# Reworking how the common down-projection LoRA is merged into the transposed `wo` weights in the first-step prologue, with new group order, banks and waits

A Trainium2 kernel in raw Bass, reviewed for correctness before it was run.

## The reference

~~~python
import numpy as np
import jax
import jax.numpy as jnp
def _softmax(x, axis=-1):
    return jax.nn.softmax(x, axis=axis)
def _gelu(x):
    return jax.nn.gelu(x, approximate=True)
def _silu(x):
    return jax.nn.silu(x)
def _sigmoid(x):
    return jax.nn.sigmoid(x)
def _layernorm(x, axis=-1, eps=1e-05):
    m = jnp.mean(x, axis=axis, keepdims=True)
    v = jnp.var(x, axis=axis, keepdims=True)
    return (x - m) / jnp.sqrt(v + eps)
def _scatter_add(tgt, idx, src, axis=0):
    return tgt.at[idx].add(src)
def _segment_sum(src, seg, n):
    return jax.ops.segment_sum(src, seg, n)
kernel_name = 'mk_cond_resid_d1_seqx_r4_6250b3'
def setup_inputs(seed: int=0):
    np.random.seed(seed)
    _w = jnp.asarray
    def _rec_inputs():
        import jax
        import jax.numpy as jnp
        _rk = jax.random.key(seed)
        x = -0.0003929 + 0.9999 * jax.random.normal(jax.random.fold_in(_rk, 1), (8, 256, 256), jnp.float32)
        _lenS = 256 - jax.random.randint(jax.random.fold_in(_rk, 7), (8,), 0, max(1, 256 // 4) + 1, jnp.int32)
        _lenS2 = 256 - jax.random.randint(jax.random.fold_in(_rk, 8), (8,), 0, max(1, 256 // 4) + 1, jnp.int32)
        itok_B_0_7 = jax.random.randint(jax.random.fold_in(_rk, 11), (8,), 0, 8, jnp.int32)
        return (x, itok_B_0_7)
    x, itok_B_0_7 = _rec_inputs()
    def _L0_cond_setup():
        import jax, jax.numpy as jnp
        import numpy as np
        B, S, D, F = (32, 128, 256, 1024)
        R_COMMON, R_DOMAIN, E = (16, 16, 8)
        ALPHA = 2.0
        def _expert_lora(x, expert_ids, Wa, Wb):
            Ab = Wa[expert_ids]
            Bb = Wb[expert_ids]
            low = jnp.einsum('bsd,brd->bsr', x, Ab)
            return ALPHA * jnp.einsum('bsr,bor->bso', low, Bb)
        key = jax.random.key(seed)
        ks = jax.random.split(key, 12)
        sd = lambda k, shape: jax.random.normal(k, shape, dtype=jnp.float32) * (1.0 / np.sqrt(shape[-1]))
        return {'hidden_states': jax.random.normal(ks[0], (B, S, D), dtype=jnp.float32), 'expert_ids': jax.random.randint(ks[1], (B,), 0, E, dtype=jnp.int32), 'wi': sd(ks[2], (F, D)), 'wo': sd(ks[3], (D, F)), 'common_wi_a': sd(ks[4], (R_COMMON, D)), 'common_wi_b': sd(ks[5], (F, R_COMMON)), 'common_wo_a': sd(ks[6], (R_COMMON, F)), 'common_wo_b': sd(ks[7], (D, R_COMMON)), 'experts_wi_a': sd(ks[8], (E, R_DOMAIN, D)), 'experts_wi_b': sd(ks[9], (F, R_DOMAIN)) * jnp.ones((E, 1, 1)) * 0.0 + sd(ks[9], (E, F, R_DOMAIN)), 'experts_wo_a': sd(ks[10], (E, R_DOMAIN, F)), 'experts_wo_b': sd(ks[11], (E, D, R_DOMAIN))}
    _L0_cond_all = _L0_cond_setup()
    _L0_cond_in = {k: v for k, v in _L0_cond_all.items() if k in ('wi', 'wo', 'common_wi_a', 'common_wi_b', 'common_wo_a', 'common_wo_b', 'experts_wi_a', 'experts_wi_b', 'experts_wo_a', 'experts_wo_b')}
    del _L0_cond_all
    return {'x': x, 'itok_B_0_7': itok_B_0_7, 'L0_cond_wi': _L0_cond_in['wi'], 'L0_cond_wo': _L0_cond_in['wo'], 'L0_cond_common_wi_a': _L0_cond_in['common_wi_a'], 'L0_cond_common_wi_b': _L0_cond_in['common_wi_b'], 'L0_cond_common_wo_a': _L0_cond_in['common_wo_a'], 'L0_cond_common_wo_b': _L0_cond_in['common_wo_b'], 'L0_cond_experts_wi_a': _L0_cond_in['experts_wi_a'], 'L0_cond_experts_wi_b': _L0_cond_in['experts_wi_b'], 'L0_cond_experts_wo_a': _L0_cond_in['experts_wo_a'], 'L0_cond_experts_wo_b': _L0_cond_in['experts_wo_b']}
def reference(x, itok_B_0_7, L0_cond_wi, L0_cond_wo, L0_cond_common_wi_a, L0_cond_common_wi_b, L0_cond_common_wo_a, L0_cond_common_wo_b, L0_cond_experts_wi_a, L0_cond_experts_wi_b, L0_cond_experts_wo_a, L0_cond_experts_wo_b):
    import jax
    import jax.numpy as jnp
    def _L0_cond_ref(hidden_states, expert_ids, wi, wo, common_wi_a, common_wi_b, common_wo_a, common_wo_b, experts_wi_a, experts_wi_b, experts_wo_a, experts_wo_b):
        import jax, jax.numpy as jnp
        import numpy as np
        B, S, D, F = (32, 128, 256, 1024)
        R_COMMON, R_DOMAIN, E = (16, 16, 8)
        ALPHA = 2.0
        def _expert_lora(x, expert_ids, Wa, Wb):
            Ab = Wa[expert_ids]
            Bb = Wb[expert_ids]
            low = jnp.einsum('bsd,brd->bsr', x, Ab)
            return ALPHA * jnp.einsum('bsr,bor->bso', low, Bb)
        x = hidden_states
        hidden_i = jnp.einsum('bsd,fd->bsf', x, wi)
        hidden_i += ALPHA * jnp.einsum('bsr,fr->bsf', jnp.einsum('bsd,rd->bsr', x, common_wi_a), common_wi_b)
        hidden_i += _expert_lora(x, expert_ids, experts_wi_a, experts_wi_b)
        hidden_i = jax.nn.relu(hidden_i)
        hidden_o = jnp.einsum('bsf,df->bsd', hidden_i, wo)
        hidden_o += ALPHA * jnp.einsum('bsr,dr->bsd', jnp.einsum('bsf,rf->bsr', hidden_i, common_wo_a), common_wo_b)
        hidden_o += _expert_lora(hidden_i, expert_ids, experts_wo_a, experts_wo_b)
        return hidden_o
    x = x + _L0_cond_ref(x, itok_B_0_7, L0_cond_wi, L0_cond_wo, L0_cond_common_wi_a, L0_cond_common_wi_b, L0_cond_common_wo_a, L0_cond_common_wo_b, L0_cond_experts_wi_a, L0_cond_experts_wi_b, L0_cond_experts_wo_a, L0_cond_experts_wo_b)
    return x
_drawn_inputs = setup_inputs
def setup_inputs(seed=0):
    import zlib
    import numpy as np
    out = dict(_drawn_inputs(seed))
    spreads = {}
    factors = {}
    for name, (base, spread) in spreads.items():
        noise = np.random.default_rng([zlib.crc32(name.encode()), seed]).standard_normal(out[name].shape)
        drawn = base * np.exp(spread * noise) if base else spread * noise
        out[name] = jnp.asarray(drawn.astype(out[name].dtype))
    for name, factor in factors.items():
        out[name] = (out[name] * factor).astype(out[name].dtype)
    return out
~~~

## The kernel before

This version passed the check below.

~~~python
from contextlib import ExitStack
import concourse.bass as bass
from concourse import mybir
F32 = mybir.dt.float32
F32R = mybir.dt.float32r
I32 = mybir.dt.int32
ALU = mybir.AluOpType
ACT = mybir.ActivationFunctionType
HI, LO = 0, 1
ALPHA = 2.0
def conditional_ffn(nc, x, ids, wi, wo, c_wi_a, c_wi_b, c_wo_a, c_wo_b, e_wi_a, e_wi_b, e_wo_a, e_wo_b, out):
    P = 128
    B, S, D = x.shape
    F = wi.shape[0]
    E, R, _ = e_wi_a.shape
    KD = D // P
    MF = F // P
    PAIR = 2
    T = PAIR * S
    TT = T // P
    STEPS = B // PAIR
    ER = E * R
    BLK = 2 * R
    KL = 3 * R
    WIN = D + R
    WC = R + D + R
    BANK = 512
    WARM_UP = 16
    PB = BANK // P
    assert ER == P and T == BANK and STEPS * PAIR == B and 4 * BLK == P and 2 * R == 32
    B_PART, B_LO, LOW_LO = [HI, LO, HI, HI], BLK, 2 * BLK
    BO_PART, BO_LO, TL_LO = [LO, HI, HI], 0, 2 * R
    WIN_AT = [0, R]
    OUT_AT = [R, 0]
    RANK_AT = [0, D]
    xv = x.rearrange("b s d -> (b s) d").rearrange("(q t p) d -> q p t d", p=P, t=TT)
    ov = out.rearrange("b s d -> (b s) d").rearrange("(q t p) d -> q t p d", p=P, t=TT)
    bi_parts = nc.dram_tensor("bi_parts", [2, ER, F], F32, kind="Internal").ap()
    bo_parts = nc.dram_tensor("bo_parts", [2, ER, D], F32, kind="Internal").ap()
    with ExitStack() as ctx:
        def sb(name, shape, dt=F32):
            return ctx.enter_context(nc.sbuf_tensor(name, shape, dt))
        def sem(name):
            return ctx.enter_context(nc.semaphore(name))
        bank_h = [ctx.enter_context(nc.psum_tensor(f"bank_h{i}", [P, BANK], F32)) for i in range(4)]
        bank_o = [ctx.enter_context(nc.psum_tensor(f"bank_o{i}", [P, BANK], F32)) for i in range(2)]
        bank_x = [ctx.enter_context(nc.psum_tensor(f"bank_x{i}", [P, BANK], F32)) for i in range(2)]
        out_bank = [bank_h[0], bank_h[1], bank_o[0], bank_o[1]]
        tl_bank = [bank_h[2], bank_h[3], bank_h[2], bank_h[3]]
        ident = sb("ident", [P, P])
        warm = sb("warm", [P, 2])
        idt = sb("idt", [1, B], I32)
        wi_nat = sb("wi_nat", [P, MF, D])
        wo_nat = sb("wo_nat", [P, KD, F])
        ai_nat = sb("ai_nat", [ER, D])
        aic_nat = sb("aic_nat", [R, D])
        ao_nat = sb("ao_nat", [ER, F])
        aoc_nat = sb("aoc_nat", [KL, F])
        bi_raw = sb("bi_raw", [P, E, MF * R])
        bi_nat = sb("bi_nat", [P, MF, ER])
        bic_nat = sb("bic_nat", [P, MF, R])
        bo_raw = sb("bo_raw", [P, E, KD * R])
        bo_nat = sb("bo_nat", [P, KD, ER])
        boc_nat = sb("boc_nat", [P, KD, R])
        bi0_raw = sb("bi0_raw", [P, PAIR, MF, R])
        bi0_nat = sb("bi0_nat", [P, PAIR, MF, P])
        bo0_raw = sb("bo0_raw", [P, PAIR, KD, R])
        bo0_nat = sb("bo0_nat", [P, PAIR, KD, KL])
        boc0_nat = sb("boc0_nat", [P, KD, KL])
        wiT = [sb(f"wiT{s}", [P, KD, F], F32R) for s in (HI, LO)]
        aiT = [sb(f"aiT{s}", [P, KD * ER + KD * R], F32R) for s in (HI, LO)]
        aoT = [sb(f"aoT{s}", [P, MF, ER], F32R) for s in (HI, LO)]
        biT = [sb(f"biT{s}", [ER, F], F32R) for s in (HI, LO)]
        boT = [sb(f"boT{s}", [ER, D], F32R) for s in (HI, LO)]
        aoc_stack = sb("aoc_stack", [KL, F], F32R)
        boc_stack = sb("boc_stack", [KL, D], F32R)
        wcat = [sb(f"wcat{s}", [P, MF, WC], F32R) for s in (HI, LO)]
        ai_stack = sb("ai_stack", [P, PAIR, KD, P], F32R)
        bi_stack = sb("bi_stack", [P, PAIR, F], F32R)
        bo_stack = sb("bo_stack", [KL, PAIR, D], F32R)
        x_nat = sb("x_nat", [P, TT, D])
        x_res = sb("x_res", [P, TT, D])
        xT = [sb(f"xT{s}", [P, KD, T], F32R) for s in (HI, LO)]
        low_stack = sb("low_stack", [P, T], F32R)
        hid = [sb(f"hid{s}", [P, MF, T], F32R) for s in (HI, LO)]
        lo_sb = [sb(f"lo_sb{i}", [P, P // R, R]) for i in range(2)]
        lo_stack = [sb(f"lo_stack{i}", [KL, P], F32R) for i in range(2)]
        o_sb = sb("o_sb", [P, TT, D])
        ids_in, x_in = sem("ids_in"), sem("x_in")
        wi_in = [sem(f"wi_in{i}") for i in range(2)]
        wo_in, ai_in, ao_in, bi_in, bo_in = (sem(n) for n in ("wo_in", "ai_in", "ao_in", "bi_in", "bo_in"))
        bi0_in = [sem(f"bi0_in{b}") for b in range(PAIR)]
        bo0_in, bic_in, boc_in, aoc_in = (sem(n) for n in ("bo0_in", "bic_in", "boc_in", "aoc_in"))
        ident_zero, ident_ready = sem("ident_zero"), sem("ident_ready")
        nat_ready, bi0_common = sem("nat_ready"), sem("bi0_common")
        bi0_expert = [sem(f"bi0_expert{b}") for b in range(PAIR)]
        warm_ready = sem("warm_ready")
        wt_done, wt_hi, wt_out = sem("wt_done"), sem("wt_hi"), sem("wt_out")
        aoc_hi, aoc_lo = sem("aoc_hi"), sem("aoc_lo")
        common_ready = sem("common_ready")
        parts_out = sem("parts_out")
        ai_ready, ao_ready = sem("ai_ready"), [sem(f"ao_ready{b}") for b in range(PAIR)]
        bi_loaded, bo_loaded = sem("bi_loaded"), [sem(f"bo_loaded{b}") for b in range(PAIR)]
        res_ready = sem("res_ready")
        xt_done, xt_hi, xt_lo = sem("xt_done"), sem("xt_hi"), sem("xt_lo")
        low_done, low_hi, low_lo = sem("low_done"), sem("low_hi"), sem("low_lo")
        up_done, hid_hi, hid_lo = sem("up_done"), sem("hid_hi"), sem("hid_lo")
        main_done, lo_copied = sem("main_done"), sem("lo_copied")
        tl_done, tl_hi, tl_lo = sem("tl_done"), sem("tl_hi"), sem("tl_lo")
        fin_done, added, stored = sem("fin_done"), sem("added"), sem("stored")
        def group(name, bank, wait, tiles=(), products=(), hi=(), lo=(), add=()):
            return dict(name=name, bank=bank, wait=wait, tiles=tiles, products=products, hi=hi, lo=lo, add=add)
        def scatter(ap, n, at=0):
            def view(t):
                return t.rearrange("n (p j) -> n j p", j=n)[:, at:at + PB, :]
            return view(ap)
        def g_wi(k, half, bank):
            tiles = [(bank[:, i * P:(i + 1) * P], wi_nat[:, half * PB + i, k * P:(k + 1) * P]) for i in range(PB)]
            to = [wiT[s][:, k, half * BANK:(half + 1) * BANK] for s in (HI, LO)]
            return group(f"wi{k}{half}", bank, [(wi_in[half], 16)], tiles, hi=[(to[HI], bank[:, :], None)],
                         lo=[(to[LO], bank[:, :], to[HI], None)])
        def g_ai(bank):
            n = KD * ER + KD * R
            tiles = [(bank[:, k * ER:(k + 1) * ER], ai_nat[:, k * P:(k + 1) * P]) for k in range(KD)]
            tiles += [(bank[:, KD * ER + k * R:KD * ER + (k + 1) * R], aic_nat[:, k * P:(k + 1) * P]) for k in range(KD)]
            return group("ai", bank, [(ai_in, 32)], tiles, hi=[(aiT[HI][:, :], bank[:, 0:n], None)],
                         lo=[(aiT[LO][:, :], bank[:, 0:n], aiT[HI][:, :], None)])
        def g_bi0(b, half, bank):
            tiles = [(bank[:, i * P:(i + 1) * P], bi0_nat[:, b, half * PB + i, :]) for i in range(PB)]
            def rows(ap, at, n):
                return scatter(ap[at:at + n, b, :], MF, half * PB)
            src = bank[:, :].rearrange("n (j p) -> n j p", p=P)
            return group(f"bi0{b}{half}", bank, [(bi0_expert[b], 1), (bi0_common, b + 1)], tiles, hi=[(rows(bi_stack, 0, P), src, None)],
                         lo=[(rows(bi_stack, B_LO, BLK), src[B_LO:B_LO + BLK], rows(bi_stack, B_LO, BLK), None)])
        def columns_pk(ap):
            return ap.rearrange("n (p k) -> n k p", k=KD)
        def g_bo0(bank):
            tiles = [(bank[0:KL, (b * KD + k) * P:(b * KD + k + 1) * P], bo0_nat[:, b, k, :])
                     for b in range(PAIR) for k in range(KD)]
            hi, lo = [], []
            for b in range(PAIR):
                src = bank[0:KL, b * KD * P:(b + 1) * KD * P].rearrange("n (k p) -> n k p", p=P)
                lo_rows = columns_pk(bo_stack[BO_LO:BO_LO + R, b, :])
                hi.append((columns_pk(bo_stack[:, b, :]), src, None))
                lo.append((lo_rows, src[BO_LO:BO_LO + R], lo_rows, None))
            return group("bo0", bank, [(nat_ready, 1)], tiles, hi=hi, lo=lo)
        def g_boc(bank):
            tiles = [(bank[0:KL, k * P:(k + 1) * P], boc0_nat[:, k, :]) for k in range(KD)]
            src = bank[0:KL, 0:KD * P].rearrange("n (k p) -> n k p", p=P)
            lo_rows = columns_pk(boc_stack[BO_LO:BO_LO + R, :])
            return group("boc", bank, [(nat_ready, 1)], tiles, hi=[(columns_pk(boc_stack[:, :]), src, ALPHA)],
                         lo=[(lo_rows, src[BO_LO:BO_LO + R], lo_rows, ALPHA)])
        def g_fold(k, half, bank):
            f = slice(half * BANK, (half + 1) * BANK)
            wait = [(aoc_lo, 1), (wt_out, OUT["boc"])] if (k, half) == (0, 0) else []
            return group(f"fold{k}{half}", bank, wait,
                         products=[(bank[:, :], boc_stack[:, k * P:(k + 1) * P], aoc_stack[:, f])],
                         add=[(wo_nat[:, k, f], bank[:, :])])
        def g_wo(i, bank):
            tiles = [(bank[:, (jj * KD + k) * P:(jj * KD + k + 1) * P], wo_nat[:, k, (2 * i + jj) * P:(2 * i + jj + 1) * P])
                     for jj in range(2) for k in range(KD)]
            to = [wcat[s][:, 2 * i:2 * i + 2, R:R + D] for s in (HI, LO)]
            src = bank[:, :].rearrange("p (j d) -> p j d", d=D)
            return group(f"wo{i}", bank, [(wt_out, OUT["fold11"])] if i == 0 else [], tiles,
                         hi=[(to[HI], src, None)], lo=[(to[LO], src, to[HI], None)])
        def g_ao(half, bank):
            tiles = [(bank[:, i * ER:(i + 1) * ER], ao_nat[:, (half * PB + i) * P:(half * PB + i + 1) * P]) for i in range(PB)]
            to = [aoT[s][:, half * PB:(half + 1) * PB, :] for s in (HI, LO)]
            src = bank[:, :].rearrange("p (j n) -> p j n", n=ER)
            return group(f"ao{half}", bank, [(ao_in, 16)], tiles, hi=[(to[HI], src, None)],
                         lo=[(to[LO], src, to[HI], None)])
        def g_bi(half, bank):
            tiles = [(bank[:, i * P:(i + 1) * P], bi_nat[:, half * PB + i, :]) for i in range(PB)]
            src = bank[:, :].rearrange("n (j p) -> n j p", p=P)
            to = [scatter(biT[s][:, :], MF, half * PB) for s in (HI, LO)]
            return group(f"bi{half}", bank, [(nat_ready, 2)], tiles, hi=[(to[HI], src, None)],
                         lo=[(to[LO], src, to[HI], None)])
        def g_bo(bank):
            tiles = [(bank[:, k * P:(k + 1) * P], bo_nat[:, k, :]) for k in range(KD)]
            src = bank[:, 0:KD * P].rearrange("n (k p) -> n k p", p=P)
            to = [columns_pk(boT[s][:, :]) for s in (HI, LO)]
            return group("bo", bank, [(nat_ready, 3)], tiles, hi=[(to[HI], src, None)],
                         lo=[(to[LO], src, to[HI], None)])
        ORDER = ["wi00", "wi10", "wi01", "wi11", "ai", "bi000", "bi001", "bi010", "bi011", "bo0", "boc",
                 "ao0", "ao1", "fold00", "fold01", "fold10", "fold11", "wo0", "wo1", "wo2", "wo3", "bo", "bi0", "bi1"]
        OUT = {name: n + 1 for n, name in enumerate(ORDER)}
        HIS = {name: n + 1 for n, name in enumerate(x for x in ORDER if not x.startswith("fold"))}
        o0, o1, x0, x1 = bank_o[0], bank_o[1], bank_x[0], bank_x[1]
        G = {g["name"]: g for g in (
            g_wi(0, 0, bank_h[0]), g_wi(1, 0, bank_h[1]), g_wi(0, 1, bank_h[2]), g_wi(1, 1, bank_h[3]),
            g_ai(o0), g_bi0(0, 0, o1), g_bi0(0, 1, x1), g_bi0(1, 0, o0), g_bi0(1, 1, o1), g_bo0(x1), g_boc(o0),
            g_ao(0, o1), g_ao(1, x1), g_fold(0, 0, x0), g_fold(0, 1, o0), g_fold(1, 0, o1), g_fold(1, 1, x1),
            g_wo(0, x0), g_wo(1, o0), g_wo(2, o1), g_wo(3, x1), g_bo(x0), g_bi(0, o0), g_bi(1, o1))}
        before, last_in = {}, {}
        for name in ORDER:
            key = G[name]["bank"].name
            before[name] = last_in.get(key)
            last_in[key] = name
        FIRST = ["wi00", "wi10", "wi01", "wi11", "ai", ("main", 0), "bi000", "bi001", ("main", 1), ("low",),
                 "bi010", "bi011", ("main", 2), "bo0", ("main", 3), ("lora", 0), ("lora", 1), "boc", "ao0", "ao1",
                 ("main", 4), ("lora", 2), ("lora", 3), "fold00", "fold01", ("main", 5), ("lora", 4), "fold10",
                 "fold11", ("main", 6), ("lora", 5), "wo0", "wo1", ("main", 7), ("lora", 6), "wo2", "wo3",
                 ("lora", 7), "bo", "bi0", "bi1"]
        def spread(copy, to, src, blocks, every=R, at=0):
            to = to.rearrange("p j (i c) -> p j i c", c=every)[:, :, :, at:at + R]
            return copy(to, src.unsqueeze(2).broadcast_to([P, src.shape[1], blocks, R]))
        def spread_ai(copy, b, at, src):
            hi, lo = (src(s).bitcast(F32) for s in (HI, LO))
            spread(copy, ai_stack[:, b, :, 0:3 * BLK], hi, 3, BLK, at)
            return copy(ai_stack[:, b, :, 3 * BLK + at:3 * BLK + at + R], lo)
        block = ctx.enter_context(nc.Block())
        @block.sync
        def _(sp):
            sp.dma_start(idt[:, :], ids.rearrange("(o n) -> o n", o=1)).then_inc(ids_in, 16)
            sp.dma_start(wi_nat[:, 0:MF // 2, :], wi.rearrange("(j p) d -> p j d", p=P)[:, 0:MF // 2, :]).then_inc(wi_in[0], 16)
            sp.wait_ge(ids_in, 16)
            first = [sp.value_load(idt[0:1, b:b + 1], min_val=0, max_val=E - 1) for b in range(PAIR)]
            sp.dma_start(ai_nat[:, :], e_wi_a.rearrange("e r d -> (e r) d")).then_inc(ai_in, 16)
            sp.dma_start(aic_nat[:, :], c_wi_a).then_inc(ai_in, 16)
            sp.dma_start(bic_nat[:, :, :], c_wi_b.rearrange("(p j) r -> p j r", p=P)).then_inc(bic_in, 16)
            for b in range(PAIR):
                sp.dma_start(bi0_raw[:, b, :, :], e_wi_b[bass.ds(first[b], 1), :, :].rearrange("o (p j) r -> (o p) j r", p=P)
                             ).then_inc(bi0_in[b], 16)
            for b in range(PAIR):
                sp.dma_start(bo0_raw[:, b, :, :], e_wo_b[bass.ds(first[b], 1), :, :].rearrange("o (p k) r -> (o p) k r", p=P)
                             ).then_inc(bo0_in, 16)
            sp.dma_start(boc_nat[:, :, :], c_wo_b.rearrange("(p k) r -> p k r", p=P)).then_inc(boc_in, 16)
            for i in range(3):
                sp.dma_start(aoc_nat[i * R:(i + 1) * R, :], c_wo_a).then_inc(aoc_in, 16)
            sp.dma_start(wo_nat[:, :, :], wo.rearrange("(k p) f -> p k f", p=P)).then_inc(wo_in, 16)
            sp.dma_start(ao_nat[:, :], e_wo_a.rearrange("e r f -> (e r) f")).then_inc(ao_in, 16)
            sp.dma_start(bi_raw[:, :, :], e_wi_b.rearrange("e (p j) r -> p e (j r)", p=P)).then_inc(bi_in, 16)
            sp.dma_start(bo_raw[:, :, :], e_wo_b.rearrange("e (p k) r -> p e (k r)", p=P)).then_inc(bo_in, 16)
            def expert_rows(step):
                rows = []
                for b in range(PAIR):
                    e = sp.value_load(idt[0:1, bass.ds(step * PAIR + b, 1)], min_val=0, max_val=E - 1)
                    rows.append(sp.snap(e * R))
                return rows
            def load_bi(rows):
                for b in range(PAIR):
                    for i, s in enumerate(B_PART):
                        sp.dma_start(bi_stack[i * BLK:i * BLK + R, b, :].bitcast(F32),
                                     bi_parts[s, bass.ds(rows[b], R), :]).then_inc(bi_loaded, 16)
            def load_bo(rows, b):
                for i, s in enumerate(BO_PART):
                    at = i * R
                    sp.dma_start(bo_stack[at:at + R, b, :].bitcast(F32),
                                 bo_parts[s, bass.ds(rows[b], R), :]).then_inc(bo_loaded[b], 16)
            def store(step, t):
                sp.wait_ge(added, step * TT + t + 1)
                sp.dma_start(ov[step, t] if isinstance(step, int) else ov[bass.ds(step, 1), t, :, :].rearrange("o p d -> (o p) d"),
                             o_sb[:, t, :]).then_inc(stored, 16)
            with sp.Fori(0, STEPS - 1) as q:
                rows = expert_rows(q + 1)
                sp.wait_ge(res_ready, q + 1)
                sp.wait_ge(xt_done, (q + 1) * KD)
                sp.dma_start(x_nat[:, :, :], xv[bass.ds(q + 1, 1), :, :, :].rearrange("o p t d -> (o p) t d")).then_inc(x_in, 16)
                sp.wait_ge(up_done, (q + 1) * MF)
                sp.wait_ge(parts_out, 64)
                load_bi(rows)
                store(q, 0)
                store(q, 1)
                sp.wait_ge(fin_done, q * TT + 2)
                load_bo(rows, 0)
                store(q, 2)
                store(q, 3)
                sp.wait_ge(fin_done, q * TT + 4)
                load_bo(rows, 1)
            for t in range(TT):
                store(STEPS - 1, t)
            sp.wait_ge(stored, STEPS * TT * 16)
        @block.gpsimd
        def _(pool):
            nc.gpsimd.memset(warm[:, :], 0.0).then_inc(warm_ready, 1)
            nc.gpsimd.memset(ident[:, :], 0.0).then_inc(ident_zero, 1)
            pool.wait_ge(ident_zero, 1)
            nc.gpsimd.affine_select(out=ident[:, :], in_=ident[:, :], compare_op=ALU.not_equal, fill=1.0, base=0,
                                    pattern=[[-1, P]], channel_multiplier=1).then_inc(ident_ready, 1)
            def experts(step):
                return [pool.value_load(idt[0:1, bass.ds(step * PAIR + b, 1)], min_val=0, max_val=E - 1)
                        for b in range(PAIR)]
            def copy_ai(at):
                for b in range(PAIR):
                    last = spread_ai(nc.gpsimd.tensor_copy, b, 0, lambda s: aiT[s][:, 0:KD * ER].rearrange("p (k n) -> p k n", k=KD)[
                        :, :, bass.ds(at[b], R)])
                last.then_inc(ai_ready, 1)
            def copy_ao(at, b):
                to = [0, R + D][b]
                for s in (HI, LO):
                    last = nc.gpsimd.tensor_copy(wcat[s][:, :, to:to + R], aoT[s][:, :, bass.ds(at[b], R)].bitcast(F32))
                last.then_inc(ao_ready[b], 1)
            pool.wait_ge(bi0_in[0], 16)
            spread(nc.gpsimd.tensor_copy, bi0_nat[:, 0, :, :], bi0_raw[:, 0, :, :], 4, BLK).then_inc(bi0_expert[0], 1)
            pool.wait_ge(ids_in, 16)
            at = [pool.snap(e * R) for e in experts(0)]
            pool.wait_ge(wt_out, OUT["ai"])
            copy_ai(at)
            pool.wait_ge(bo0_in, 32)
            pool.wait_ge(boc_in, 16)
            for b in range(PAIR):
                spread(nc.gpsimd.tensor_copy, bo0_nat[:, b, :, :], bo0_raw[:, b, :, :], 3)
            spread(nc.gpsimd.tensor_copy, boc0_nat[:, :, :], boc_nat[:, :, :], 3).then_inc(nat_ready, 1)
            pool.wait_ge(bi_in, 16)
            nc.gpsimd.tensor_copy(bi_nat[:, :, :].rearrange("p j (e r) -> p j e r", r=R),
                                  bi_raw[:, :, :].rearrange("p e (j r) -> p j e r", r=R)).then_inc(nat_ready, 1)
            pool.wait_ge(bo_in, 16)
            nc.gpsimd.tensor_copy(bo_nat[:, :, :].rearrange("p k (e r) -> p k e r", r=R),
                                  bo_raw[:, :, :].rearrange("p e (k r) -> p k e r", r=R)).then_inc(nat_ready, 1)
            pool.wait_ge(wt_out, OUT["ao1"])
            for b in range(PAIR):
                copy_ao(at, b)
            with pool.Fori(0, STEPS - 1) as q:
                at = [pool.snap(e * R) for e in experts(q + 1)]
                pool.wait_ge(low_done, q + 1)
                copy_ai(at)
                pool.wait_ge(main_done, q * TT + 2)
                copy_ao(at, 0)
                pool.wait_ge(main_done, q * TT + 4)
                copy_ao(at, 1)
        @block.scalar
        def _(act):
            act.dma_start(x_nat[:, :, :], xv[0]).then_inc(x_in, 16)
            act.dma_start(wi_nat[:, MF // 2:, :], wi.rearrange("(j p) d -> p j d", p=P)[:, MF // 2:, :]).then_inc(wi_in[1], 16)
            act.wait_ge(warm_ready, 1)
            nc.scalar.copy(warm[:, 1:2], warm[:, 0:1])
            def group_hi(name):
                g = G[name]
                if g["hi"]:
                    act.wait_ge(wt_done, OUT[name])
                    for out_, src, scale in g["hi"]:
                        last = nc.scalar.copy(out_, src) if scale is None else nc.scalar.mul(out_, src, scale)
                    last.then_inc(wt_hi, 1)
            def x_hi(step):
                for k in range(KD):
                    act.wait_ge(xt_done, step * KD + k + 1)
                    nc.scalar.copy(xT[HI][:, k, :], bank_x[k][:, :]).then_inc(xt_hi, 1)
            def lowi_hi(step):
                act.wait_ge(low_done, step + 1)
                nc.scalar.mul(low_stack[:, :], bank_x[0][:, :], ALPHA).then_inc(low_hi, 1)
            def hidden_hi(step, m):
                act.wait_ge(up_done, step * MF + m + 1)
                nc.scalar.activation(hid[HI][:, m, :], bank_h[m % 4][:, :], ACT.Relu).then_inc(hid_hi, 1)
            def low_copy(step, t):
                act.wait_ge(main_done, step * TT + t + 1)
                at = RANK_AT[t // (TT // PAIR)]
                ranks = out_bank[t][:, at:at + R]
                nc.scalar.copy(lo_sb[t % 2][:, :, :], ranks.unsqueeze(1).broadcast_to([P, P // R, R])).then_inc(lo_copied, 1)
            def tl_part(step, t):
                act.wait_ge(tl_done, step * TT + t + 1)
                nc.scalar.mul(lo_stack[t % 2][:, :], tl_bank[t][0:KL, 0:P], ALPHA).then_inc(tl_hi, 1)
            def down(step, more):
                low_copy(step, 0)
                tl_part(step, 0)
                if more:
                    x_hi(step + 1)
                low_copy(step, 1)
                tl_part(step, 1)
                low_copy(step, 2)
                low_copy(step, 3)
                tl_part(step, 2)
                tl_part(step, 3)
                if more:
                    lowi_hi(step + 1)
            x_hi(0)
            for what in FIRST:
                if isinstance(what, str):
                    group_hi(what)
                    if what == "ai":
                        act.wait_ge(wt_out, OUT["ai"])
                        for b in range(PAIR):
                            last = spread_ai(nc.scalar.copy, b, R,
                                             lambda s: aiT[s][:, KD * ER:].rearrange("p (k n) -> p k n", k=KD))
                        last.then_inc(common_ready, 1)
                        act.wait_ge(bi0_in[1], 16)
                        spread(nc.scalar.copy, bi0_nat[:, 1, :, :], bi0_raw[:, 1, :, :], 4, BLK).then_inc(bi0_expert[1], 1)
                    if what == "boc":
                        act.wait_ge(aoc_in, 3 * 16)
                        nc.scalar.copy(aoc_stack[:, :], aoc_nat[:, :]).then_inc(aoc_hi, 1)
                elif what[0] == "low":
                    lowi_hi(0)
                elif what[0] == "lora":
                    hidden_hi(0, what[1])
            act.wait_ge(wt_out, OUT["bo"])
            for s in (HI, LO):
                act.dma_start(bo_parts[s], boT[s][:, :].bitcast(F32)).then_inc(parts_out, 16)
            act.wait_ge(wt_out, OUT["bi1"])
            for s in (HI, LO):
                act.dma_start(bi_parts[s], biT[s][:, :].bitcast(F32)).then_inc(parts_out, 16)
            with act.Fori(0, STEPS - 1) as q:
                down(q, True)
                for m in range(MF):
                    hidden_hi(q + 1, m)
            down(STEPS - 1, False)
        @block.vector
        def _(dve):
            def lo_part(out_, src, scale, hi):
                op = ALU.max if scale is None else ALU.mult
                return nc.vector.scalar_tensor_tensor(out=out_, in0=src, scalar=0.0 if scale is None else scale,
                                                      in1=hi.bitcast(F32), op0=op, op1=ALU.subtract)
            def group_out(name):
                g = G[name]
                if g["add"]:
                    dve.wait_ge(wt_done, OUT[name])
                    dve.wait_ge(wo_in, 16)
                    for part, src in g["add"]:
                        last = nc.vector.tensor_tensor(part, src, part, ALU.add)
                else:
                    dve.wait_ge(wt_hi, HIS[name])
                    for out_, src, hi, scale in g["lo"]:
                        last = (nc.vector.tensor_tensor(out_, src, hi.bitcast(F32), ALU.subtract) if scale is None
                                else lo_part(out_, src, scale, hi))
                last.then_inc(wt_out, 1)
            def x_lo(step):
                for k in range(KD):
                    dve.wait_ge(xt_hi, step * KD + k + 1)
                    nc.vector.tensor_tensor(xT[LO][:, k, :], bank_x[k][:, :], xT[HI][:, k, :].bitcast(F32),
                                            ALU.subtract).then_inc(xt_lo, 1)
            def keep_x(step):
                dve.wait_ge(x_in, (step + 1) * 16)
                if not isinstance(step, int):
                    dve.wait_ge(added, step * TT)
                nc.vector.tensor_copy(x_res[:, :, :], x_nat[:, :, :]).then_inc(res_ready, 1)
            def lowi_lo(step):
                dve.wait_ge(low_hi, step + 1)
                rows = low_stack[LOW_LO:LOW_LO + BLK, :]
                lo_part(rows, bank_x[0][LOW_LO:LOW_LO + BLK, :], ALPHA, rows).then_inc(low_lo, 1)
            def hidden_lo(step, m):
                dve.wait_ge(hid_hi, step * MF + m + 1)
                lo_part(hid[LO][:, m, :], bank_h[m % 4][:, :], None, hid[HI][:, m, :]).then_inc(hid_lo, 1)
            def tl_lo_part(step, t):
                dve.wait_ge(tl_hi, step * TT + t + 1)
                rows = lo_stack[t % 2][TL_LO:KL, :]
                lo_part(rows, tl_bank[t][TL_LO:KL, 0:P], ALPHA, rows).then_inc(tl_lo, 1)
            def add(step, t):
                b = t // (TT // PAIR)
                dve.wait_ge(fin_done, step * TT + t + 1)
                if t == 0:
                    dve.wait_ge(res_ready, step + 1)
                    dve.wait_ge(stored, step * TT * 16)
                nc.vector.tensor_tensor(o_sb[:, t, :], out_bank[t][:, OUT_AT[b]:OUT_AT[b] + D], x_res[:, t, :],
                                        ALU.add).then_inc(added, 1)
            def down(step, more):
                tl_lo_part(step, 0)
                if more:
                    x_lo(step + 1)
                add(step, 0)
                tl_lo_part(step, 1)
                add(step, 1)
                tl_lo_part(step, 2)
                tl_lo_part(step, 3)
                add(step, 2)
                add(step, 3)
                if more:
                    lowi_lo(step + 1)
                    keep_x(step + 1)
            x_lo(0)
            for what in FIRST:
                if isinstance(what, str):
                    group_out(what)
                    if what == "wi11":
                        dve.wait_ge(bic_in, 16)
                        for b in range(PAIR):
                            spread(nc.vector.tensor_copy, bi0_nat[:, b, :, :], bic_nat[:, :, :], 4, BLK, R).then_inc(bi0_common, 1)
                    if what == "boc":
                        dve.wait_ge(aoc_hi, 1)
                        rows = aoc_stack[TL_LO:KL, :]
                        nc.vector.tensor_tensor(rows, aoc_nat[TL_LO:KL, :], rows.bitcast(F32), ALU.subtract).then_inc(aoc_lo, 1)
                elif what[0] == "low":
                    lowi_lo(0)
                elif what[0] == "lora":
                    hidden_lo(0, what[1])
                    if what[1] == 3:
                        keep_x(0)
            with dve.Fori(0, STEPS - 1) as q:
                down(q, True)
                for m in range(MF):
                    hidden_lo(q + 1, m)
            down(STEPS - 1, False)
        @block.tensor
        def _(pe):
            def run_group(name):
                g = G[name]
                for s, v in g["wait"]:
                    pe.wait_ge(s, v)
                if before[name]:
                    pe.wait_ge(wt_out, OUT[before[name]])
                for dst, src in g["tiles"]:
                    last = nc.tensor.transpose(dst, src, ident[0:src.shape[0], 0:src.shape[0]])
                for dst, lhsT, rhs in g["products"]:
                    last = nc.tensor.matmul(dst, lhsT, rhs, start=True, stop=True)
                last.then_inc(wt_done, 1)
            def transpose_x(step):
                pe.wait_ge(x_in, (step + 1) * 16)
                for k in range(KD):
                    for t in range(TT):
                        last = nc.tensor.transpose(bank_x[k][:, t * P:(t + 1) * P], x_nat[:, t, k * P:(k + 1) * P],
                                                   ident[:, :])
                    last.then_inc(xt_done, 1)
            def low_in(step, b):
                if b == 0:
                    pe.wait_ge(xt_lo, (step + 1) * KD)
                    pe.wait_ge(ai_ready, step + 1)
                cols = slice(b * S, (b + 1) * S)
                for k in range(KD):
                    for s in (HI, LO):
                        last = nc.tensor.matmul(bank_x[0][:, cols], ai_stack[:, b, k, :], xT[s][:, k, cols],
                                                start=(k == 0 and s == HI), stop=(k == KD - 1 and s == LO))
                if b == PAIR - 1:
                    last.then_inc(low_done, 1)
            def up_main(step, m):
                if m >= 4:
                    pe.wait_ge(hid_lo, step * MF + m - 3)
                f = slice(m * P, (m + 1) * P)
                for i, (k, sw, sx) in enumerate((k, sw, sx) for k in range(KD)
                                                for sw, sx in ((HI, HI), (HI, LO), (LO, HI))):
                    nc.tensor.matmul(bank_h[m % 4][:, :], wiT[sw][:, k, f], xT[sx][:, k, :], start=(i == 0), stop=False)
            def up_lora(step, m):
                if m == 0:
                    pe.wait_ge(low_lo, step + 1)
                    if isinstance(step, int):
                        pe.wait_ge(wt_out, OUT["bi011"])
                    else:
                        pe.wait_ge(bi_loaded, step * PAIR * 4 * 16)
                for b in range(PAIR):
                    cols = slice(b * S, (b + 1) * S)
                    last = nc.tensor.matmul(bank_h[m % 4][:, cols], bi_stack[:, b, m * P:(m + 1) * P],
                                            low_stack[:, cols], start=False, stop=(b == PAIR - 1))
                last.then_inc(up_done, 1)
            def up(step):
                for m in range(MF + 1):
                    if m < MF:
                        up_main(step, m)
                    if m > 0:
                        up_lora(step, m - 1)
            def first_up():
                for what in FIRST:
                    if isinstance(what, str):
                        if what == "bi001":
                            pe.wait_ge(xt_lo, KD)
                        if what == "fold00":
                            pe.wait_ge(low_lo, 1)
                        run_group(what)
                    elif what[0] == "low":
                        pe.wait_ge(common_ready, 1)
                        low_in(0, 0)
                        low_in(0, 1)
                    elif what[0] == "lora":
                        up_lora(0, what[1])
                    else:
                        m = what[1]
                        if m == 0:
                            pe.wait_ge(xt_lo, KD)
                            pe.wait_ge(wt_out, OUT["wi10"])
                        if m == 2:
                            pe.wait_ge(wt_out, OUT["wi11"])
                        up_main(0, m)
            def main(step, t):
                b = t // (TT // PAIR)
                tok = slice(t * P, (t + 1) * P)
                win = slice(WIN_AT[b], WIN_AT[b] + WIN)
                if t % (TT // PAIR) == 0:
                    pe.wait_ge(ao_ready[b], step + 1)
                if t == 1:
                    pe.wait_ge(hid_lo, step * MF + 6)
                if t == 2:
                    pe.wait_ge(wt_out, OUT["bi1"])
                    pe.wait_ge(added, step * TT)
                for m in range(MF):
                    if t == 0:
                        pe.wait_ge(hid_lo, step * MF + max(m + 1, 5))
                    for i, (sh, sw) in enumerate(((HI, HI), (HI, LO), (LO, HI))):
                        last = nc.tensor.matmul(out_bank[t][:, 0:WIN], hid[sh][:, m, tok], wcat[sw][:, m, win],
                                                start=(m == 0 and i == 0), stop=(m == MF - 1 and i == 2))
                last.then_inc(main_done, 1)
            def turn_low(step, t):
                pe.wait_ge(lo_copied, step * TT + t + 1)
                if t < 2:
                    pe.wait_ge(hid_lo, step * MF + 7 + t)
                nc.tensor.transpose(tl_bank[t][:, 0:P], lo_sb[t % 2][:, :, :].rearrange("p i r -> p (i r)"),
                                    ident[:, :]).then_inc(tl_done, 1)
            def fin(step, t):
                b = t // (TT // PAIR)
                pe.wait_ge(tl_lo, step * TT + t + 1)
                if t % (TT // PAIR) == 0:
                    pe.wait_ge(bo_loaded[b], step * 3 * 16)
                nc.tensor.matmul(out_bank[t][:, OUT_AT[b]:OUT_AT[b] + D], lo_stack[t % 2][:, :], bo_stack[:, b, :],
                                 start=False, stop=True, skip_group_check=True).then_inc(fin_done, 1)
            def down(step, more):
                main(step, 0)
                main(step, 1)
                turn_low(step, 0)
                if more:
                    transpose_x(step + 1)
                main(step, 2)
                fin(step, 0)
                turn_low(step, 1)
                main(step, 3)
                fin(step, 1)
                turn_low(step, 2)
                if more:
                    low_in(step + 1, 0)
                turn_low(step, 3)
                if more:
                    low_in(step + 1, 1)
                fin(step, 2)
                fin(step, 3)
            pe.wait_ge(ident_ready, 1)
            for _ in range(WARM_UP):
                nc.tensor.transpose(bank_h[0][:, 0:P], ident[:, :], ident[:, :])
            transpose_x(0)
            first_up()
            pe.wait_ge(wt_out, OUT["wo3"])
            with pe.Fori(0, STEPS - 1) as q:
                down(q, True)
                up(q + 1)
            down(STEPS - 1, False)
_INS = ["x", "itok_B_0_7", "L0_cond_wi", "L0_cond_wo", "L0_cond_common_wi_a", "L0_cond_common_wi_b",
        "L0_cond_common_wo_a", "L0_cond_common_wo_b", "L0_cond_experts_wi_a", "L0_cond_experts_wi_b",
        "L0_cond_experts_wo_a", "L0_cond_experts_wo_b"]
def kernel(**inputs):
    import numpy as np
    import concourse.bacc as bacc
    from concourse.bass_utils import run_bass_kernel_spmd
    nc = bacc.Bacc("TRN2", target_bir_lowering=False, num_devices=1)
    arrays, args = {}, []
    for name in _INS:
        a = np.ascontiguousarray(inputs[name])
        arrays[f"in_{name}"] = a
        args.append(nc.dram_tensor(f"in_{name}", a.shape, mybir.dt.from_np(a.dtype), kind="ExternalInput").ap())
    args.append(nc.dram_tensor("out_0", inputs["x"].shape, F32, kind="ExternalOutput").ap())
    conditional_ffn(nc, *args)
    result = run_bass_kernel_spmd(nc, [arrays], core_ids=[0])
    return result.results[0]["out_0"]
~~~

## The change

The common down LoRA used to be multiplied out in four `fold` groups, added to `wo_nat` on the Vector engine, and only then transposed into `wcat`. The new version transposes `wo_nat` directly and lets the Tensor engine accumulate `aoc_stack.T @ boc_stack` onto the transposed tiles in the same PSUM bank. That removes four groups, four Vector adds and the separate `HIS` count. The remaining groups are reordered and given new banks, so that the `wo` work starts earlier and overlaps the first up projection.

~~~diff
--- before.py
+++ after.py
@@ -107,10 +107,10 @@
         up_done, hid_hi, hid_lo = sem("up_done"), sem("hid_hi"), sem("hid_lo")
         main_done, lo_copied = sem("main_done"), sem("lo_copied")
         tl_done, tl_hi, tl_lo = sem("tl_done"), sem("tl_hi"), sem("tl_lo")
         fin_done, added, stored = sem("fin_done"), sem("added"), sem("stored")
-        def group(name, bank, wait, tiles=(), products=(), hi=(), lo=(), add=()):
-            return dict(name=name, bank=bank, wait=wait, tiles=tiles, products=products, hi=hi, lo=lo, add=add)
+        def group(name, bank, wait, tiles=(), products=(), hi=(), lo=()):
+            return dict(name=name, bank=bank, wait=wait, tiles=tiles, products=products, hi=hi, lo=lo)
         def scatter(ap, n, at=0):
             def view(t):
                 return t.rearrange("n (p j) -> n j p", j=n)[:, at:at + PB, :]
             return view(ap)
@@ -149,20 +149,16 @@
             src = bank[0:KL, 0:KD * P].rearrange("n (k p) -> n k p", p=P)
             lo_rows = columns_pk(boc_stack[BO_LO:BO_LO + R, :])
             return group("boc", bank, [(nat_ready, 1)], tiles, hi=[(columns_pk(boc_stack[:, :]), src, ALPHA)],
                          lo=[(lo_rows, src[BO_LO:BO_LO + R], lo_rows, ALPHA)])
-        def g_fold(k, half, bank):
-            f = slice(half * BANK, (half + 1) * BANK)
-            wait = [(aoc_lo, 1), (wt_out, OUT["boc"])] if (k, half) == (0, 0) else []
-            return group(f"fold{k}{half}", bank, wait,
-                         products=[(bank[:, :], boc_stack[:, k * P:(k + 1) * P], aoc_stack[:, f])],
-                         add=[(wo_nat[:, k, f], bank[:, :])])
         def g_wo(i, bank):
             tiles = [(bank[:, (jj * KD + k) * P:(jj * KD + k + 1) * P], wo_nat[:, k, (2 * i + jj) * P:(2 * i + jj + 1) * P])
                      for jj in range(2) for k in range(KD)]
             to = [wcat[s][:, 2 * i:2 * i + 2, R:R + D] for s in (HI, LO)]
             src = bank[:, :].rearrange("p (j d) -> p j d", d=D)
-            return group(f"wo{i}", bank, [(wt_out, OUT["fold11"])] if i == 0 else [], tiles,
+            products = [(bank[:, jj * D:(jj + 1) * D], aoc_stack[:, (2 * i + jj) * P:(2 * i + jj + 1) * P], boc_stack[:, :])
+                        for jj in range(2)]
+            return group(f"wo{i}", bank, [(wo_in, 16), (aoc_lo, 1), (wt_out, OUT["boc"])], tiles, products,
                          hi=[(to[HI], src, None)], lo=[(to[LO], src, to[HI], None)])
         def g_ao(half, bank):
             tiles = [(bank[:, i * ER:(i + 1) * ER], ao_nat[:, (half * PB + i) * P:(half * PB + i + 1) * P]) for i in range(PB)]
             to = [aoT[s][:, half * PB:(half + 1) * PB, :] for s in (HI, LO)]
@@ -181,27 +177,25 @@
             to = [columns_pk(boT[s][:, :]) for s in (HI, LO)]
             return group("bo", bank, [(nat_ready, 3)], tiles, hi=[(to[HI], src, None)],
                          lo=[(to[LO], src, to[HI], None)])
         ORDER = ["wi00", "wi10", "wi01", "wi11", "ai", "bi000", "bi001", "bi010", "bi011", "bo0", "boc",
-                 "ao0", "ao1", "fold00", "fold01", "fold10", "fold11", "wo0", "wo1", "wo2", "wo3", "bo", "bi0", "bi1"]
+                 "wo0", "wo1", "ao0", "ao1", "wo2", "wo3", "bo", "bi0", "bi1"]
         OUT = {name: n + 1 for n, name in enumerate(ORDER)}
-        HIS = {name: n + 1 for n, name in enumerate(x for x in ORDER if not x.startswith("fold"))}
         o0, o1, x0, x1 = bank_o[0], bank_o[1], bank_x[0], bank_x[1]
         G = {g["name"]: g for g in (
             g_wi(0, 0, bank_h[0]), g_wi(1, 0, bank_h[1]), g_wi(0, 1, bank_h[2]), g_wi(1, 1, bank_h[3]),
             g_ai(o0), g_bi0(0, 0, o1), g_bi0(0, 1, x1), g_bi0(1, 0, o0), g_bi0(1, 1, o1), g_bo0(x1), g_boc(o0),
-            g_ao(0, o1), g_ao(1, x1), g_fold(0, 0, x0), g_fold(0, 1, o0), g_fold(1, 0, o1), g_fold(1, 1, x1),
-            g_wo(0, x0), g_wo(1, o0), g_wo(2, o1), g_wo(3, x1), g_bo(x0), g_bi(0, o0), g_bi(1, o1))}
+            g_wo(0, x0), g_wo(1, o1), g_ao(0, x1), g_ao(1, o0), g_wo(2, x0), g_wo(3, o1), g_bo(x1), g_bi(0, o0),
+            g_bi(1, x0))}
         before, last_in = {}, {}
         for name in ORDER:
             key = G[name]["bank"].name
             before[name] = last_in.get(key)
             last_in[key] = name
         FIRST = ["wi00", "wi10", "wi01", "wi11", "ai", ("main", 0), "bi000", "bi001", ("main", 1), ("low",),
-                 "bi010", "bi011", ("main", 2), "bo0", ("main", 3), ("lora", 0), ("lora", 1), "boc", "ao0", "ao1",
-                 ("main", 4), ("lora", 2), ("lora", 3), "fold00", "fold01", ("main", 5), ("lora", 4), "fold10",
-                 "fold11", ("main", 6), ("lora", 5), "wo0", "wo1", ("main", 7), ("lora", 6), "wo2", "wo3",
-                 ("lora", 7), "bo", "bi0", "bi1"]
+                 "bi010", "bi011", ("main", 2), "bo0", ("main", 3), ("lora", 0), ("lora", 1), "boc",
+                 ("main", 4), ("lora", 2), ("lora", 3), "wo0", "wo1", ("main", 5), ("lora", 4), "ao0", "ao1",
+                 ("main", 6), ("lora", 5), "wo2", "wo3", ("main", 7), ("lora", 6), "bo", "bi0", ("lora", 7), "bi1"]
         def spread(copy, to, src, blocks, every=R, at=0):
             to = to.rearrange("p j (i c) -> p j i c", c=every)[:, :, :, at:at + R]
             return copy(to, src.unsqueeze(2).broadcast_to([P, src.shape[1], blocks, R]))
         def spread_ai(copy, b, at, src):
@@ -325,13 +319,12 @@
             act.wait_ge(warm_ready, 1)
             nc.scalar.copy(warm[:, 1:2], warm[:, 0:1])
             def group_hi(name):
                 g = G[name]
-                if g["hi"]:
-                    act.wait_ge(wt_done, OUT[name])
-                    for out_, src, scale in g["hi"]:
-                        last = nc.scalar.copy(out_, src) if scale is None else nc.scalar.mul(out_, src, scale)
-                    last.then_inc(wt_hi, 1)
+                act.wait_ge(wt_done, OUT[name])
+                for out_, src, scale in g["hi"]:
+                    last = nc.scalar.copy(out_, src) if scale is None else nc.scalar.mul(out_, src, scale)
+                last.then_inc(wt_hi, 1)
             def x_hi(step):
                 for k in range(KD):
                     act.wait_ge(xt_done, step * KD + k + 1)
                     nc.scalar.copy(xT[HI][:, k, :], bank_x[k][:, :]).then_inc(xt_hi, 1)
@@ -399,18 +392,12 @@
                 return nc.vector.scalar_tensor_tensor(out=out_, in0=src, scalar=0.0 if scale is None else scale,
                                                       in1=hi.bitcast(F32), op0=op, op1=ALU.subtract)
             def group_out(name):
                 g = G[name]
-                if g["add"]:
-                    dve.wait_ge(wt_done, OUT[name])
-                    dve.wait_ge(wo_in, 16)
-                    for part, src in g["add"]:
-                        last = nc.vector.tensor_tensor(part, src, part, ALU.add)
-                else:
-                    dve.wait_ge(wt_hi, HIS[name])
-                    for out_, src, hi, scale in g["lo"]:
-                        last = (nc.vector.tensor_tensor(out_, src, hi.bitcast(F32), ALU.subtract) if scale is None
-                                else lo_part(out_, src, scale, hi))
+                dve.wait_ge(wt_hi, OUT[name])
+                for out_, src, hi, scale in g["lo"]:
+                    last = (nc.vector.tensor_tensor(out_, src, hi.bitcast(F32), ALU.subtract) if scale is None
+                            else lo_part(out_, src, scale, hi))
                 last.then_inc(wt_out, 1)
             def x_lo(step):
                 for k in range(KD):
                     dve.wait_ge(xt_hi, step * KD + k + 1)
@@ -469,9 +456,9 @@
                 elif what[0] == "low":
                     lowi_lo(0)
                 elif what[0] == "lora":
                     hidden_lo(0, what[1])
-                    if what[1] == 3:
+                    if what[1] == 6:
                         keep_x(0)
             with dve.Fori(0, STEPS - 1) as q:
                 down(q, True)
                 for m in range(MF):
@@ -487,9 +474,9 @@
                     pe.wait_ge(wt_out, OUT[before[name]])
                 for dst, src in g["tiles"]:
                     last = nc.tensor.transpose(dst, src, ident[0:src.shape[0], 0:src.shape[0]])
                 for dst, lhsT, rhs in g["products"]:
-                    last = nc.tensor.matmul(dst, lhsT, rhs, start=True, stop=True)
+                    last = nc.tensor.matmul(dst, lhsT, rhs, start=False, stop=True, skip_group_check=True)
                 last.then_inc(wt_done, 1)
             def transpose_x(step):
                 pe.wait_ge(x_in, (step + 1) * 16)
                 for k in range(KD):
@@ -537,9 +524,9 @@
                 for what in FIRST:
                     if isinstance(what, str):
                         if what == "bi001":
                             pe.wait_ge(xt_lo, KD)
-                        if what == "fold00":
+                        if what == "wo0":
                             pe.wait_ge(low_lo, 1)
                         run_group(what)
                     elif what[0] == "low":
                         pe.wait_ge(common_ready, 1)
~~~

## The check

The check is the build for the chip, then a run in the instruction-level simulator with its race detector on. The run must end, and the outputs must be finite and agree with the reference within bounds. The ways it can end:

A. it passes
B. a data race: two accesses to the same memory (SBUF, PSUM or DRAM) that nothing orders, a PSUM bank conflict among them
C. a semaphore race: a wait that different increments can meet, or an increment or clear that is not ordered with a wait and can change what the wait sees
D. deadlock or hang: instructions wait on each other for ever, whether the build finds the cycle, the simulator stops, or the run times out
E. NaN or inf turns up in an output or on the way
F. wrong values: finite, but they differ from the reference by more than the check allows
G. a read of memory that was never written or still holds another tile's data, or an access out of bounds
H. the build refuses the kernel: no space, an operand or instruction that the hardware rules do not allow, or a check of the builder such as low-precision accumulation
I. the chip stops the program with an error

## The review, before the run

**Accumulating onto the transposes (least trusted).** `run_group` for `wo{i}` first issues four fp32 transposes into one 2 KiB bank, at columns 0:128, 128:256, 256:384 and 384:512. It then issues two products, at columns 0:256 and 256:512, with `start=False, stop=True, skip_group_check=True`. The sum is right only if the written-bits of all 512 columns are set when the products run.

The Trainium skill's "PSUM — Partial Sum Buffer" page says that a starting write clears the bits, not the data, of the whole bank on the quadrants it writes. It then sets the bits of its own columns only. An fp32 transpose does set its bits.

Each `nc.tensor.transpose` call carries no start argument. Since transposes overwrite reused banks correctly elsewhere (`transpose_x` after `low_in`, for example), each most likely starts its own group. The four transposes then behave as follows:
- The second clears the bits of 0:128, the third those of 128:256, and the fourth those of 256:384.
- Only 384:512 is still marked when the products start.
- Product `jj=0` finds 0:256 clear and overwrites both transposed tiles.
- Product `jj=1` overwrites 256:384 and adds only on 384:512.

Three quarters of `wo` would vanish from `wcat`, leaving only the LoRA product there. Even f-tiles lose every d, and odd f-tiles lose d below 128. With hidden rms near 2 and `wo` entries near 1/32 over 1024 terms, the lost part is about 2 per output for d below 128 and about 1.5 above. Everything stays finite. `skip_group_check` silences the simulator on this point. The older `fin` use is sound because one starting matmul over `0:WIN` marked all its columns.

The escape is a simulator that clears bits only over the written columns, or treats transposes as plain marked writes. The passing version does not settle this, because it never accumulated onto columns whose own start was followed by another start in that bank.

**Product layout: safe.** `aoc_stack[:, f tile]` [48,128] and `boc_stack` [48,256] give [f, d], matching the transposed tile order `(jj*KD+k)*P`. The stacked parts pair as LO·HI, HI·HI and HI·LO, with ALPHA in `boc_stack`. The shape equals that of `fin`.

**Counts: safe.** `ORDER` has 20 names in the same order as the strings of `FIRST`. Every group now has `hi`, so `wt_hi` and `wt_out` both rise once per group and `dve.wait_ge(wt_hi, OUT[name])` is right. `wo3` is 17, `ao1` is 15 and `bi1` is 20.

**Banks: safe.**
- `wo0` takes `x0` after `low_lo >= 1`, which covers both readers of the low result.
- `before` orders `wo1` after `bi011`, `ao0` after `bo0`, `ao1` after `boc`, `wo2` after `wo0`, `wo3` after `wo1`, `bo` after `ao0`, `bi0` after `ao1` and `bi1` after `wo2`.
- `bi1` now sits in `x0`, which `transpose_x(step + 1)` rewrites before `main(2)` waits on `bi1`. `turn_low(0)` waits on `lo_copied`, and ACT increments that only after `act.wait_ge(wt_out, OUT["bi1"])`, so the order holds.

**Inputs: safe.** Each `wo` group waits for `wo_in` 16, `aoc_lo` 1 and `boc`. Nothing writes `wo_nat` after its DMA.

**`wcat`: safe.** Pool writes the rank columns while ACT and DVE write `R:R+D`. PE waits for `wo3` and `ao_ready`.

**Deadlock: none found.** `main 4` to `main 7` need `hid_lo` 1 to 4, from loras 0 to 3, all earlier in `FIRST`. `aoc_lo` follows `boc` on DVE and `aoc_hi` on ACT, both ahead of `wo0`. `keep_x(0)` after lora 6 only delays the SP load, and it waits solely on the first `x_in`.

Chances: A 20%, B 3%, C 1%, D 2%, E 1%, F 68%, G 2%, H 3%, I 0%.

Forecast: F.

## The result

The version gave wrong values.

~~~text
output 0 (8, 256, 256): relative error 2.812e-01 (under 2e-2 is asked for); farthest at (2, 175, 50): -6.240447044372559 for 5.088660717010498
~~~

## The repair

A later version passed the same check. Against the failing version:

~~~diff
--- before.py
+++ after.py
@@ -472,10 +472,11 @@
                     pe.wait_ge(s, v)
                 if before[name]:
                     pe.wait_ge(wt_out, OUT[before[name]])
-                for dst, src in g["tiles"]:
-                    last = nc.tensor.transpose(dst, src, ident[0:src.shape[0], 0:src.shape[0]])
-                for dst, lhsT, rhs in g["products"]:
-                    last = nc.tensor.matmul(dst, lhsT, rhs, start=False, stop=True, skip_group_check=True)
+                for i, (dst, src) in enumerate(g["tiles"]):
+                    last = nc.tensor.matmul(dst, src, ident[0:src.shape[0], 0:src.shape[0]], is_transpose=True,
+                                            start=(i == 0), stop=(not g["products"] and i == len(g["tiles"]) - 1))
+                for i, (dst, lhsT, rhs) in enumerate(g["products"]):
+                    last = nc.tensor.matmul(dst, lhsT, rhs, start=False, stop=(i == len(g["products"]) - 1))
                 last.then_inc(wt_done, 1)
             def transpose_x(step):
                 pe.wait_ge(x_in, (step + 1) * 16)
~~~

## Why

**The fault.** In `run_group` the `wo` groups issue four `nc.tensor.transpose` calls into one bank. They then issue two products with `start=False, stop=True, skip_group_check=True`, which are meant to add to what the transposes left. A product adds only in columns whose written-bits are set, and most of those bits are clear by then.

Each transpose call starts a group of its own. A starting write clears the bits of the whole 2 KiB bank on its quadrants and then sets only its own columns. For one `wo{i}` group the order is:

1. The transpose into 0:128 sets 0:128.
2. The transpose into 128:256 clears the bank and sets 128:256.
3. The transpose into 256:384 does the same, so only 256:384 is set.
4. The transpose into 384:512 does the same, so only 384:512 is set.
5. The product for `jj=0` writes 0:256. All its bits are clear, so it overwrites both transposed tiles.
6. The product for `jj=1` overwrites 256:384 and adds on 384:512.

ACT and DVE then copy the bank into `wcat`. Even f-tiles have lost `wo` for every d, and odd f-tiles have lost it for d below 128. That is three quarters of `wo`. The LoRA product itself is intact, so every value stays finite.

**The size of the error.** From the scales in `setup_inputs`, the hidden variance before relu is about 1 + 4 + 4 = 9, so its mean square after relu is about 4.5. The output variance is about 1 (x) + 4.5 (`wo`) + 18 (common LoRA) + 18 (expert LoRA) = 41.5. The lost variance is 4.5 for d below 128 and 2.25 above, 3.375 on average.

If the tool's relative error is a ratio of norms, that gives sqrt(3.375 / 41.5) = 0.285, against the reported 2.812e-01. Losing all of `wo` would give about 0.33, and losing half about 0.23. The farthest element, `(2, 175, 50)`, has d = 50, in the half that lost the most.

**The repair.** The decisive part is `is_transpose=True` with `start=(i == 0)`. Only the first transpose clears the bank. The next three find clear bits, so they overwrite and mark their columns. All 512 columns are then set, and both products add. The computed values change, so this is a cure and not a silenced check.

The `stop` terms and the removal of `skip_group_check=True` go with it. They make the transposes and products one group that the simulator can check, but they do not bring the sum back. For groups without products the new flags change no values, because each tile has its own columns.

The reordered `ORDER` and `FIRST`, the new banks, the `wt_hi` count by `OUT` and the move of `keep_x(0)` stay in the passing version, so they are not the fault.

**Not settled.** The body of `nc.tensor.transpose` is not shown. That it sets the start flag is inferred from the repair and from the size of the error. Changing only the `start` flags while keeping `skip_group_check=True` was not run. How the tool defines its relative error is not shown.

## On a chip

A chip would very probably go wrong in the same way, with wrong numbers and no error. The Trainium skill's "PSUM — Partial Sum Buffer" page reports for trn2 that a starting write clears the bits of its whole bank on the quadrants it writes, and that a later non-starting matmul then overwrites. That each `nc.tensor.transpose` carries the start flag is inferred from the repair, and no chip run is shown.

## The review in hindsight

The forecast of F was right, and the result bears out the mechanism. The deciding step was to walk the four transposes through the bank in order, ending with "Only 384:512 is still marked when the products start." The review then asked what each product would find there.

It supported the hidden start flag from code that passes: `transpose_x` rewrites `bank_x[0]` after `low_in` has left its columns 256:512 marked. It also read `skip_group_check` as hiding the question rather than answering it. Its contrast with `fin`, where one starting matmul over `0:WIN` marked every column, shows the condition that the new products lacked.

The review gave the lost amount per output but did not set it against the size of the whole output. That division needs only the scales in `setup_inputs`. It gives about 0.285, well above any rounding-level bound, though it does not settle whether the mechanism holds.

## What to carry to other kernels

When a change accumulates onto data already in a PSUM bank, list every earlier write to that bank with its start flag, and follow the written-bits column by column in each 32-partition quadrant. Several starting writes packed side by side on the same quadrants are harmless while nothing accumulates, but only the last one's columns remain marked for an add. Where such an add must follow, check that, in each use of the bank, the first write on each quadrant carries the start flag and the later ones do not. Check also that the earlier writes mark their columns: on trn2 a PE transpose of 1- or 2-byte elements clears the bank's bits whatever its flag, so this ordering of flags does not help there. Treat a flag that skips the group check as a place to do this count by hand.
